# A change to a kernel

A Trainium2 kernel in raw Bass. Each change is traced through the code before it is run; then its result is given, and at the end why.

## The inputs

From the reference program:

~~~python
kernel_name = 'mk_flamingo_gated_d4_seqx_r4_97f1f4'
~~~

The reference program's inputs, by name, type and shape:

~~~text
x: float32 [2, 1024, 256]
ctx_1024: float32 [2, 77, 256]
mask_Bx1x1xS2_fk0: float32 [2, 1, 1, 77]
mask_BxS2_bf1: bool [2, 77]
mask_BxS2_bk0: bool [2, 77]
g_xattn: float32 [4]
g_ffn: float32 [4]
L0_xattn_Wq: float32 [256, 256]
L0_xattn_bq: float32 [256]
L0_xattn_Wk: float32 [256, 256]
L0_xattn_bk: float32 [256]
L0_xattn_Wv: float32 [256, 256]
L0_xattn_bv: float32 [256]
L0_xattn_Wo: float32 [256, 256]
L0_xattn_bo: float32 [256]
L0_ffn_routing_token: float32 [256]
L0_ffn_light_gamma: float32 [256]
L0_ffn_light_w1: float32 [256, 128]
L0_ffn_light_b1: float32 [128]
L0_ffn_light_w2: float32 [128, 256]
L0_ffn_light_b2: float32 [256]
L0_ffn_heavy_gamma: float32 [256]
L0_ffn_heavy_w1: float32 [256, 1024]
L0_ffn_heavy_b1: float32 [1024]
L0_ffn_heavy_w2: float32 [1024, 256]
L0_ffn_heavy_b2: float32 [256]
L1_xattn_g_x: float32 [256]
L1_xattn_b_x: float32 [256]
L1_xattn_g_l: float32 [256]
L1_xattn_b_l: float32 [256]
L1_xattn_Wq: float32 [256, 1024]
L1_xattn_Wkv: float32 [256, 2048]
L1_xattn_Wout: float32 [1024, 256]
L1_xattn_g_o: float32 [256]
L1_xattn_b_o: float32 [256]
L1_ffn_w1: float32 [1024, 256]
L1_ffn_conv_w: float32 [1024, 1, 3]
L1_ffn_conv_b: float32 [1024]
L1_ffn_w2: float32 [256, 1024]
L2_xattn_Wq: float32 [256, 256]
L2_xattn_bq: float32 [256]
L2_xattn_Wk: float32 [256, 256]
L2_xattn_bk: float32 [256]
L2_xattn_Wv: float32 [256, 256]
L2_xattn_bv: float32 [256]
L2_xattn_Wo: float32 [256, 256]
L2_xattn_bo: float32 [256]
L2_ffn_wg: float32 [8, 256]
L2_ffn_bg: float32 [8]
L2_ffn_Wgate: float32 [8, 1024, 256]
L2_ffn_Wup: float32 [8, 1024, 256]
L2_ffn_Wdown: float32 [8, 256, 1024]
L3_xattn_ln_x_g: float32 [256]
L3_xattn_ln_x_b: float32 [256]
L3_xattn_ln_l_g: float32 [256]
L3_xattn_ln_l_b: float32 [256]
L3_xattn_q_gamma: float32 [64]
L3_xattn_k_gamma: float32 [64]
L3_xattn_W_q: float32 [256, 256]
L3_xattn_W_kv: float32 [256, 512]
L3_xattn_W_out: float32 [256, 256]
L3_xattn_b_out: float32 [256]
L3_ffn_ln1_w: float32 [256]
L3_ffn_ln1_b: float32 [256]
L3_ffn_w_qkv: float32 [256, 768]
L3_ffn_w_proj: float32 [256, 256]
L3_ffn_ln2_w: float32 [256]
L3_ffn_ln2_b: float32 [256]
L3_ffn_gate_w: float32 [256, 8]
L3_ffn_gate_b: float32 [8]
L3_ffn_w1: float32 [8, 256, 1024]
L3_ffn_w2: float32 [8, 1024, 256]
~~~

## The kernel

This version passes the check below. Parts that the changes do not touch are left out, as marked.

~~~python
from contextlib import ExitStack
import concourse.bass as bass
from concourse import mybir
import numpy as np
P = 128
B, S, D = 2, 1024, 256
TOK = B * S
KD = D // P
NT = S // P
TT = TOK // P
CH = 512
NC = TOK // CH
CT = CH // P
SC = 77
# ... lines 15 to 29 left out
    def add(self, ins):
        self.n += 1
        ins.then_inc(self.sem, 1)
    def wait(self, passed=None):
        if passed is None:
            self.eng.wait_ge(self.sem, self.base + self.n)
        else:
            pause(self.eng, self.sem, self.base + self.n, passed)
# ... lines 38 to 46 left out
class Consts:
    def __init__(self, nc):
        self.nc, self.taken = nc, []
    def semaphore(self, name):
        self.taken.append(self.nc.alloc_semaphore(name))
# ... lines 52 to 60 left out
def setup(nc, ctx, io):
    c = Consts(nc)
    def sb(name, shape, dt=F32):
        return ctx.enter_context(nc.sbuf_tensor(name, shape, dt))
# ... lines 65 to 75 left out
    io["slots_in"] = nc.dram_tensor("slots_in", (slot_tiles(2) * SLOTS, D), F32, kind="Internal").ap()
    io["slots_out"] = nc.dram_tensor("slots_out", (slot_tiles(2) * SLOTS, D), F32, kind="Internal").ap()
# ... lines 78 to 107 left out
def norm_stats(nc, dve, step, x, stats, mv, n, parts=P):
# ... lines 109 to 113 left out
def norm_apply(nc, dve, step, out, x, mv, rstd, std, n, parts=P):
# ... lines 115 to 120 left out
def plan16(n_kt, cross):
    units, look = 16, 2 if cross else 1
    paces = (2,) if cross else (2, 3, 3, 2, 2, 2, 2, 0)
    if cross:
        jobs = {(0, 0): [("q", 0, 2)], (2, 0): [("q", 0, 3)], (3, 0): [("xt", 1, 0)], (4, 0): [("xt", 1, 1), ("q", 1, 0)], (6, 0): [("q", 1, 1)],
                (8, 0): [("q", 1, 2), ("wo", 0, 0)], (9, 0): [("wo", 0, 1)], (10, 0): [("q", 1, 3)], (15, 0): [("wo", 1, 0)]}
        norm_at = 2
    else:
        jobs = {(5, 1): [("xt", 1, 0)], (5, 3): [("xt", 1, 1)], (5, 5): [("v", 1, 0)], (6, 1): [("v", 1, 1)], (6, 3): [("q", 1, 0)], (6, 5): [("k", 1, 0)],
# ... lines 130 to 135 left out
    events, slot, ring = [], 0, 0
    def job(kind, *at):
        nonlocal slot
        events.append((kind, slot, *at))
        slot += 1
    def maxima(u, steps):
        nonlocal ring
        for k in steps:
            events.append(("max", ring, u, k))
            ring += 2
# ... lines 146 to 197 left out
    at = {(e[2], e[3]): e[1] for e in events if e[0] == "scores"}
    return [(e[0], at[e[2], e[3]], e[2], e[3]) if e[0] == "values" else e for e in events]
def attention16(nc, c, name, x_in, x_out, w, gate, ctx_t=None, mask=None, ln=None, twice=False, slots=None):
    QUADS, RING, PROBS = 4, 3, 3
# ... lines 202 to 210 left out
    with ExitStack() as ctx:
        def sb(n, shape, dt=F32):
            return ctx.enter_context(nc.sbuf_tensor(f"{name}_{n}", shape, dt))
        slot_ps = ctx.enter_context(nc.psum_tensor(f"{name}_slot", [P, 4, 512], F32))
        ring = ctx.enter_context(nc.psum_tensor(f"{name}_ring", [P, RING, 512], F32))
# ... lines 216 to 226 left out
        Q, Qb = sb("Q", [P, QUADS, S]), sb("Qb", [P, QUADS, S], BF16)
        K, Kb = sb("K", [P, QUADS, nk]), sb("Kb", [P, QUADS, nk], BF16)
# ... lines 229 to 271 left out
        def _(pool):
# ... lines 273 to 285 left out
            if slots is not None:
                pool.dma_start(slots.rearrange("(n p) d -> p n d", p=P),
                               c.zeros[:].unsqueeze(1).broadcast_to([P, slots.shape[0] // P, D])).then_inc(c.cleared, 16)
# ... lines 289 to 292 left out
            for e in plan:
                if e[0] in ("q", "k"):
                    low_terms(*e)
                if e[0] == "kc":
                    pool.wait_ge(s["slot_done"], e[1] + 1)
                    pool.tensor_copy(Kb[:], K[:]).then_inc(s["low_ready"], 1)
# ... lines 299 to 305 left out
        def _(pe):
# ... lines 307 to 354 left out
            def maxima(r, u, k):
                b, q, h = parts_of(u)
                free_banks(r, 2)
                if k == 0:
                    pe.wait_ge(s["low_ready"], max(low_at["q", b, q], low_at["kc" if cross else ("k", b, q)]))
                for t in (range(4) if cross else [k // 4]):
                    at = h * CH + t * P
                    for e in range(2):
                        j = 2 * (k % 2 if cross else k // 2 % 2) + e
                        rows = slice(32 * j, 32 * j + 32)
                        bank = ring[:, (r + e) % RING, :]
                        out, keys = (bank[:, t * P:t * P + SC], slice(b * SC, b * SC + SC)) if cross else (bank, slice(k % 2 * CH, k % 2 * CH + CH))
                        last = nc.tensor.matmul(out, Qb[rows, q, at:at + P], Kb[rows, q, keys], start=True, stop=True, tile_position=(32 * j, 0))
                last.then_inc(s["max_psum"], 1)
# ... lines 369 to 374 left out
            def scores(m, u, i):
# ... lines 376 to 380 left out
                at = b * SC if cross else i * P
                for j in range(4):
                    rows = slice(32 * j, 32 * j + 32)
                    last = nc.tensor.matmul(slot_ps[0:kw, (m + j // 2) % 2 * 2 + j % 2, :], K[rows, q, at:at + kw], Q[rows, q, h * CH:(h + 1) * CH],
# ... lines 385 to 408 left out
            for e in plan:
# ... lines 410 to 419 left out
                elif e[0] == "max":
                    maxima(*e[1:])
# ... lines 422 to 430 left out
        def _(act):
            def deviations(b):
                act.wait_ge(s["var_ready"], b * rounds + 1)
                nc.scalar.activation(std[:, b, :], mv[:, b, :, 1], ACT.Sqrt, bias=c.eps[:, 0:1]).then_inc(s["std_ready"], 1)
                if twice:
                    act.wait_ge(s["var_ready"], b * rounds + 2)
                    nc.scalar.activation(std2[:, b, :], var2[:, b, :], ACT.Sqrt, bias=c.eps[:, 0:1]).then_inc(s["std_ready"], 1)
            def context_keys(m):
                act.wait_ge(s["slot_ready"], m + 1)
                for q in range(QUADS):
                    ins = nc.scalar.activation(K[:, q, :], slot_ps[:, q // 3, q % 3 * nk:q % 3 * nk + nk], ACT.Identity, bias=bqk[:, 4 + q:5 + q])
                ins.then_inc(s["slot_done"], 1)
            def context_values(m):
                act.wait_ge(s["slot_ready"], m + 1)
                nc.scalar.activation(V[0:SC, :, 0, :], slot_ps[0:SC, m % 2 * 2:m % 2 * 2 + 2, :], ACT.Copy).then_inc(s["slot_done"], 1)
            def turn_x(m, b, k):
# ... lines 447 to 449 left out
                else:
                    ins = nc.scalar.activation(xT[:, k, :], s2[m % 2], ACT.Copy)
                ins.then_inc(s["slot_done"], 1)
            def project(kind, m, b, q):
                act.wait_ge(s["slot_ready"], m + 1)
                if kind == "q":
                    ins = nc.scalar.activation(Q[:, q, :], s2[m % 2], ACT.Identity, bias=bqk[:, q:q + 1], scale=0.25)
                else:
                    ins = nc.scalar.activation(K[:, q, :], s2[m % 2], ACT.Identity, bias=bqk[:, 4 + q:5 + q])
                ins.then_inc(s["slot_done"], 1)
            def project_values(m, b, half):
                act.wait_ge(s["slot_ready"], m + 1)
                nc.scalar.activation(V[:, b, 4 * half:4 * half + 4, :].rearrange("p t (h d) -> p (t h) d", d=32)[:, :, 0:16],
                                     s2[m % 2].rearrange("p (h d) -> p h d", d=16), ACT.Copy).then_inc(s["slot_done"], 1)
# ... lines 464 to 470 left out
            def keep_sums(u):
# ... lines 472 to 474 left out
                nc.scalar.activation(raw[u % 2][:], pv[:], ACT.Copy).then_inc(s["raw_ready"], 1)
            def project_out(m, b, half):
# ... lines 477 to 479 left out
                if gate is None:
                    ins = nc.scalar.activation(res[:], s2[m % 2], ACT.Copy)
                else:
                    ins = nc.scalar.activation(res[:], s2[m % 2], ACT.Copy, scale=c.gates[:, gate:gate + 1])
# ... lines 484 to 515 left out
        def _(dve):
            step, div = Tally(dve, s["norm_step"]), Tally(dve, s["div_step"])
            def statistics(b):
# ... lines 519 to 528 left out
                step.add(nc.vector.reciprocal(rstd[:, b, :], std[:, b, :]))
                step.wait()
                if twice:
# ... lines 532 to 535 left out
                    step.add(nc.vector.reciprocal(rstd2[:, b, :], std2[:, b, :]))
# ... lines 537 to 548 left out
            def maxima(r, u, k, seen):
                dve.wait_ge(s["max_psum"], seen)
                for e in range(2):
                    bank = ring[:, (r + e) % RING, :]
                    if cross:
                        j = 2 * (k % 2) + e
                        ins = nc.vector.tensor_reduce(W[:, u % W_BUFS, :, 32 * j + 16:32 * j + 17], bank.rearrange("p (t n) -> p t n", t=4)[:, :, 0:SC],
                                                      AX.X, ALU.max)
                    else:
                        col = k // 4 * 4 + 2 * (k // 2 % 2) + e
                        ins = nc.vector.tensor_reduce(halves[:, k % 2, col:col + 1], bank, AX.X, ALU.max)
                    ins.then_inc(s["ring_done"], 1)
            def turn(r, u):
# ... lines 562 to 571 left out
                at = slice(h * CH, (h + 1) * CH)
                nc.vector.scalar_tensor_tensor(Q[:, q, at], ring[:, r % RING, :], -1.0, Q[:, q, at], ALU.mult, ALU.add).then_inc(s["shifted"], 1)
                dve.wait_ge(s["shifted"], u + 1)
                dve.sem_inc(s["ring_done"], 1)
            def divide(u):
# ... lines 577 to 583 left out
                div.add(nc.vector.reciprocal(inv[:], turned[:].rearrange("p (c r) -> p c r", r=32)[:, :, 16]))
                div.wait()
                div.add(nc.vector.transpose(rsum[:], inv[:].unsqueeze(2).broadcast_to([P, CH // 32, 32])))
# ... lines 587 to 595 left out
            for e in plan:
# ... lines 597 to 606 left out
                elif e[0] == "max":
                    seen += 1
                    maxima(*e[1:], seen)
                elif e[0] == "turn":
                    turn(*e[1:])
                elif e[0] == "divide":
                    divide(e[1])
                elif e[0] == "wo":
# ... lines 615 to 623 stand in the diff
        nonlocal slot
        events.append((kind, slot, *at))
        slot += 1
    def maxima(n):
        nonlocal ring, n_max, n_turn
        for at, k, after in waiting[:n]:
            events.append(("max", ring, at, k, n_max))
            ring, n_max = ring + 2, n_max + 1
            if after is not None:
                events.append(("tops", n_turn, at, *after))
                ready.append((n_turn, at, *after))
                n_turn += 1
        del waiting[:n]
    def turn(n):
        for at in ready[:n]:
            job("turn", *at)
        del ready[:n]
    def sums(at, h):
        nonlocal ring
        events.append(("sums", ring, at, h))
        ring += 1
    def steps(at, ts, after):
        ks = [k for t in ts for k in (2 * t, 2 * t + 1)] + [2 * NT + t // 4 for t in ts[::4]]
        return [(at, k, after if k == ks[-1] else None) for k in ks]
    def close(at, h):
        if at % pairs == pairs - 1:
            events.append(("close", None, at // pairs * 2 + h))
    events += [("cnorm", None), ("norm", None, 0)]
    job("cx")
    events.append(("norm", None, 1))
    job("xt", 0)
# ... lines 655 to 661 stand in the diff
    maxima(8)
    turn(1)
    for at in range(phases):
        more = at + 1 < phases
# ... lines 666 to 681 stand in the diff
                    if h and left > 0:
                        maxima(1)
                        left -= 1
                else:
                    for kt in (2 * g - 2, 2 * g - 1):
                        events.append(("value", None, at, h, kt))
                    if left > 0:
                        maxima(1)
# ... lines 690 to 702 stand in the diff
                    if left > 0:
                        maxima(1)
                        left -= 1
                if at == 0 and g == 4:
                    job("xt", 2 + h)
                if at == 0 and g == 2:
                    events.append(("norm", None, 2 + h))
                if g == 2 and 1 <= at <= 2:
                    events.append(("bias", None, 2 * at - 2 + h))
        assert not waiting and not ready
    end = (phases - 1, 1)
    events.append(("value", None, *end, NT))
    sums(*end)
    job("wo", *end)
    close(*end)
    return events
def cross64(nc, c, name, x_in, x_out, w_qkv, w_o, gate, ctx_in, mask, mask_t, ln, rms=None, out_ln=None, out_b=None):
    PAIRS = w_qkv.shape[0]
    U = B * PAIRS
    n_keys = S + SC
    KT = NT + 1
# ... lines 724 to 726 left out
    CW = 96
    plan = plan64(PAIRS, rms is not None)
    jobs = [e for e in plan if e[0] in ("cx", "xt", "q", "k", "c", "qs", "ks", "cs", "v")]
    projected = {e[0:1] + e[2:]: n + 1 for n, e in enumerate(jobs)}
    slot_of = {e[0:1] + e[2:]: e[1] for e in jobs}
# ... lines 732 to 735 left out
    with ExitStack() as ctx:
        def sb(n, shape, dt=F32):
            return ctx.enter_context(nc.sbuf_tensor(f"{name}_{n}", shape, dt))
        x, lT = sb("x", [P, TT, D]), sb("lT", [P, KD, TOK])
        slots = ctx.enter_context(nc.psum_tensor(f"{name}_slots", [P, 4, 512], F32))
        ring = ctx.enter_context(nc.psum_tensor(f"{name}_ring", [P, RING, 512], F32))
# ... lines 742 to 744 left out
        cx = sb("cx", [SC, B, D])
# ... lines 746 to 748 left out
        power = sb("power", [P, S // 32])
        cstats, cmv, csize = sb("cstats", [SC, B, 6]), sb("cmv", [SC, B, 2]), sb("csize", [SC, B])
        cT = sb("cT", [P, KD, B * SC])
# ... lines 752 to 754 left out
        Q, K = [sb(f"Q{i}", [P, S]) for i in range(2)], [sb(f"K{i}", [P, KT * P]) for i in range(2)]
        V = [sb(f"V{i}", [P, KT, P]) for i in range(2)]
        Qb, Kb = [sb(f"Qb{i}", [P, S], BF16) for i in range(2)], [sb(f"Kb{i}", [P, n_keys], BF16) for i in range(2)]
# ... lines 758 to 766 left out
        mask_in, mask_col = sb("mask_in", [1, B * SC], U8), sb("mask_col", [SC, B], U8)
        mrow, mcol = sb("mrow", [P, B, 4, SC], BF16), sb("mcol", [P, B])
        ob = sb("ob", [P, D])
        rest = [(wo, w_o), (ob, row_tile(out_b if out_ln is None else out_ln[1], P))]
        if out_ln is not None:
            og = sb("og", [P, D])
            ostats, omv = sb("ostats", [P, CT, 6]), sb("omv", [P, CT, 2])
            osize, olean = sb("osize", [P, CT]), sb("olean", [P, CT])
            rest.append((og, row_tile(out_ln[0], P)))
# ... lines 776 to 782 stand in the diff
                 "cvar_ready csize_ready var_ready size_ready pool_step xn_ready proj_done slot_done0 slot_done1 q_ready k_ready kc_ready qb_ready kb_ready kcb_ready "
                 "max_psum ring_done top_ready turn_step w_ready turn_psum score_psum value_done pool_added raw_ready sums_ready div_step root_turned root_ready root_step "
                 "wo_psum acc_ready close_step ovar_ready olean_ready acc_normed bias_added scaled stored dve_step")
        s = {n: c.semaphore(f"{name}_{n}") for n in names.split()}
        x_loaded, out_ready = [[c.semaphore(f"{name}_{n}{i}") for i in range(NC)] for n in ("x_loaded", "out_ready")]
# ... lines 788 to 800 left out
        def _(sp):
# ... lines 802 to 806 left out
            sp.dma_start(cx[:], ctx_in.rearrange("(b p) d -> p b d", p=SC)).then_inc(s["c_loaded"], 16)
# ... lines 808 to 810 left out
            sp.dma_start(mask_in[:], mask.rearrange("b n -> (b n)").unsqueeze(0)).then_inc(s["mask_loaded"], 16)
# ... lines 812 to 825 left out
        def _(pool):
            for i in range(2):
                pool.memset(V[i][:, NT, :], 0.0).then_inc(s["rows_set"], 1)
                pool.memset(K[i][:, n_keys:], 0.0).then_inc(s["rows_set"], 1)
# ... lines 830 to 832 left out
            if rms is not None:
                pool.memset(sq[2][:], 0.0).then_inc(s["rows_set"], 1)
            step = Tally(pool, s["pool_step"])
            step.add(pool.memset(power[:], -0.5))
            step.wait()
            if rms is not None:
                pool.wait_ge(s["rest_loaded"], n_rest)
                step.add(pool.tensor_scalar(gam[:, 0:1], gam[:, 0:1], 0.125, None, ALU.mult))
# ... lines 841 to 843 left out
                return pool.tensor_scalar(to, to, -1.0, None, ALU.mult)
            def norm(n):
                pool.wait_ge(s["var_ready"], n + 1)
                step.add(pool.tensor_scalar(size[:, n, :], mv[:, n, :, 1], 1.0 + EPS, EPS * EPS, ALU.mult, ALU.add))
                step.wait()
# ... lines 849 to 860 stand in the diff
                if out_ln is not None:
                    pool.tensor_scalar(og[:], og[:], c.gates[:, gate:gate + 1], None, ALU.mult).then_inc(s["gates_ready"], 1)
            def add_bias(n):
                pool.wait_ge(s["gates_ready"], 2 if out_ln is not None else 1)
                pool.wait_ge(s["xn_ready"], n + 1)
                chunk = x[:, n * CT:(n + 1) * CT, :]
                pool.tensor_tensor(chunk, chunk, ob[:].unsqueeze(1).broadcast_to([P, CT, D]), ALU.add).then_inc(s["bias_added"], 1)
            def close(n):
# ... lines 869 to 872 left out
                step.add(pool.tensor_tensor(osize[:], osize[:], power[:, 0:CT], ALU.pow))
# ... lines 874 to 878 left out
                pool.tensor_tensor(part, part, og[:].unsqueeze(1).broadcast_to([P, CT, D]), ALU.mult).then_inc(s["scaled"], 1)
# ... lines 880 to 882 left out
            for e in plan:
# ... lines 884 to 887 left out
                elif e[0] == "cnorm":
                    pool.wait_ge(s["cvar_ready"], 1)
                    step.add(pool.tensor_scalar(csize[:], cmv[:, :, 1], EPS, None, ALU.add))
                    step.wait()
# ... lines 892 to 899 stand in the diff
                    m, at, h, kt = e[1:]
                    n = item(at, h, kt)
                    g = 2 * at + h
                    if kt == 1:
# ... lines 904 to 914 left out
        def _(pe):
            pe.wait_ge(s["rows_set"], rows_total)
            def turn_context(m):
                out = slot_free(pe, m)
                pe.wait_ge(s["cx_ready"], 1)
                for k in range(KD):
                    for b in range(B):
                        last = nc.tensor.transpose(out[:, k * CH + b * P:k * CH + b * P + SC], cx[:, b, k * P:(k + 1) * P], c.ident[0:SC, 0:SC])
# ... lines 923 to 930 left out
            def project(kind, m, at):
# ... lines 932 to 943 left out
                elif kind in ("qs", "ks", "cs"):
                    j = "qkc".index(kind[0])
                    slot_used(pe, slot_of[kind[0], at])
                    for cols in ([slice(0, CW)] if kind == "cs" else [slice(0, HALF), slice(HALF, S)]):
                        last = nc.tensor.matmul(out[:, cols], c.half64[:], sq[j][:, cols], start=True, stop=True)
                elif kind == "c":
                    if at == 0:
                        slot_used(pe, slot_of["cx",])
                    here = slice(b * SC, (b + 1) * SC)
                    for k in range(KD):
                        nc.tensor.matmul(out[:, 0:SC], wi[:, 1, k, :], cT[:, k, here], start=k == 0, stop=k == KD - 1)
                    for k in range(KD):
                        last = nc.tensor.matmul(out[0:SC, CH:CH + P], cT[:, k, here], wi[:, 2, k, :], start=k == 0, stop=k == KD - 1)
# ... lines 957 to 962 left out
            def max_step(u, at, k, seen):
                t, h = divmod(k, 2)
                i = at % 2
                if k == 0:
                    if rms is None:
                        for kind in ("q", "k"):
                            slot_used(pe, slot_of[kind, at])
                    else:
                        for n in ("qb_ready", "kb_ready"):
                            pe.wait_ge(s[n], at + 1)
                if t == NT:
                    pe.wait_ge(s["kcb_ready"], at + 1)
# ... lines 975 to 978 left out
                if t < NT:
                    for e in range(2):
                        d = slice(64 * e, 64 * e + 64)
                        last = nc.tensor.matmul(ring[:, (u + e) % RING, :], Qb[i][d, t * P:(t + 1) * P], Kb[i][d, h * CH:(h + 1) * CH],
                                                start=True, stop=True, tile_position=(64 * e, 0))
                else:
                    for e in range(2):
                        d = slice(64 * e, 64 * e + 64)
                        out = ring[:, (u + e) % RING, :].rearrange("p (t n) -> p t n", t=4)[:, :, 0:SC]
                        nc.tensor.matmul(out, ones_b[d, :], mrow[d, at // PAIRS, :, :], start=True, stop=False, tile_position=(64 * e, 0))
                    for n in range(4):
                        for e in range(2):
                            d = slice(64 * e, 64 * e + 64)
                            last = nc.tensor.matmul(ring[:, (u + e) % RING, n * P:n * P + SC], Qb[i][d, (4 * h + n) * P:(4 * h + n + 1) * P],
                                                    Kb[i][d, S:n_keys], start=False, stop=n == 3, tile_position=(64 * e, 0))
                last.then_inc(s["max_psum"], 1)
            def turn(m, n, lo, hi):
                out = slot_free(pe, m)
                pe.wait_ge(s["w_ready"], n + 1)
                for t in range(lo, hi):
# ... lines 999 to 1002 left out
            def score(m, at, h, kt):
                i = at % 2
                if h == 0 and kt == 0:
                    for n in ("q_ready", "k_ready"):
                        pe.wait_ge(s[n], at + 1)
                if h == 0 and kt == NT:
                    pe.wait_ge(s["kc_ready"], at + 1)
                out = slot_free(pe, m)
                for e in range(2):
                    d = slice(64 * e, 64 * e + 64)
                    nc.tensor.matmul(out[:, e * HALF:(e + 1) * HALF], K[i][d, kt * P:(kt + 1) * P], Q[i][d, h * HALF:(h + 1) * HALF],
# ... lines 1014 to 1017 left out
                for e in range(2):
                    d = slice(64 * e, 64 * e + 64)
# ... lines 1020 to 1050 left out
            for e in plan:
# ... lines 1052 to 1057 left out
                elif e[0] == "turn":
                    m, n, at, lo, hi = e[1:]
                    turn(m, n, lo, hi)
# ... lines 1061 to 1068 left out
                elif e[0] in ("q", "k", "c", "qs", "ks", "cs", "v"):
                    project(*e)
        @block.scalar
        def _(act):
# ... lines 1073 to 1080 left out
            def keep_context(m):
                act.wait_ge(s["ln_loaded"], 16)
                act.wait_ge(s["proj_done"], projected["cx",])
                for k in range(KD):
                    for b in range(B):
                        ins = nc.scalar.activation(cT[:, k, b * SC:(b + 1) * SC], s2[m % 2][:, k * CH + b * P:k * CH + b * P + SC], ACT.Identity,
# ... lines 1087 to 1094 left out
            def evacuate(kind, m, at):
                ps, i = s2[m % 2], at % 2
                act.wait_ge(s["proj_done"], projected[kind, at])
                if rms is not None and kind in ("q", "k", "c"):
                    j = "qkc".index(kind)
                    cols = slice(0, SC) if kind == "c" else slice(0, S)
                    nc.scalar.activation(raw_in[j][:, cols], ps[:, cols], ACT.Copy)
                    ins = nc.scalar.activation(sq[j][:, cols], ps[:, cols], ACT.Square, scale=0.125)
                    if kind == "c":
                        ins = nc.scalar.activation(V[i][0:SC, NT, :], ps[0:SC, CH:CH + P], ACT.Copy)
                elif kind == "q":
                    nc.scalar.activation(Q[i][:], ps, ACT.Copy, scale=0.125).then_inc(s["q_ready"], 1)
                    ins = nc.scalar.activation(Qb[i][:], ps, ACT.Copy, scale=0.125)
                elif kind == "k":
                    nc.scalar.activation(K[i][:, 0:S], ps, ACT.Copy).then_inc(s["k_ready"], 1)
                    ins = nc.scalar.activation(Kb[i][:, 0:S], ps, ACT.Copy)
                elif kind == "c":
                    nc.scalar.activation(K[i][:, S:n_keys], ps[:, 0:SC], ACT.Copy).then_inc(s["kc_ready"], 1)
                    nc.scalar.activation(Kb[i][:, S:n_keys], ps[:, 0:SC], ACT.Copy).then_inc(s["kcb_ready"], 1)
                    ins = nc.scalar.activation(V[i][0:SC, NT, :], ps[0:SC, CH:CH + P], ACT.Copy)
# ... lines 1115 to 1131 stand in the diff
                    part = acc[:, n * CT + t, :]
                    ins = nc.scalar.activation(part, part, ACT.Identity, scale=osize[:, t:t + 1], bias=olean[:, t:t + 1])
                ins.then_inc(s["acc_normed"], 1)
            def exponentials(m, at, h, kt):
# ... lines 1136 to 1149 left out
            for e in plan:
                if e[0] == "score":
                    exponentials(*e[1:])
                elif e[0] == "turn":
                    m, n, at, lo, hi = e[1:]
                    cols = slice(lo * P, hi * P)
                    act.wait_ge(s["turn_psum"], n + 1)
                    nc.scalar.activation(shift[at % 2][:, cols], s2[m % 2][:, cols], ACT.Copy).then_inc(slot_done[m % 2], 1)
                elif e[0] == "norm":
                    normalise(e[2])
                elif e[0] == "cx":
                    keep_context(e[1])
                elif e[0] == "xt":
                    keep_x(*e[1:])
# ... lines 1164 to 1170 stand in the diff
        def _(dve):
            step, turn_step, div = Tally(dve, s["dve_step"]), Tally(dve, s["turn_step"]), Tally(dve, s["div_step"])
            root_step, closing = Tally(dve, s["root_step"]), Tally(dve, s["close_step"])
            step.add(nc.vector.memset(mcol[:], -1e30))
# ... lines 1175 to 1188 left out
            def masks():
                dve.wait_ge(s["mask_loaded"], 32)
                step.wait()
                for e in range(2):
                    ins = nc.vector.tensor_scalar(mrow[64 * e:64 * e + 1], mask_in[:].rearrange("p (b n) -> p b n", b=B).unsqueeze(2).broadcast_to([1, B, 4, SC]),
                                                  1e30, -1e30, ALU.mult, ALU.add)
                ins.then_inc(s["mrow_ready"], 1)
                nc.vector.tensor_scalar(mcol[0:SC, :], mask_col[:], 1e30, -1e30, ALU.mult, ALU.add).then_inc(s["mrow_ready"], 1)
# ... lines 1197 to 1205 left out
                ins.then_inc(s["var_ready"], 1)
            def turn_roots(kind, m, at):
                j = ("qs", "ks", "cs").index(kind)
                dve.wait_ge(s["proj_done"], projected[kind, at])
# ... lines 1210 to 1223 stand in the diff
                    dve.wait_ge(s["top_ready"], len([e for e in turns if e[2] < at]))
                dve.wait_ge(s["max_psum"], seen + 1)
                for e in range(2):
                    bank = ring[:, (u + e) % RING, :]
                    if t < NT:
                        ins = nc.vector.tensor_reduce(tops[:, e * NT + t, h:h + 1], bank, AX.X, ALU.max)
                    else:
                        ins = nc.vector.tensor_reduce(tops[:, e * NT + 4 * h:e * NT + 4 * h + 4, 2:3],
                                                      bank.rearrange("p (t n) -> p t n", t=4)[:, :, 0:SC], AX.X, ALU.max)
                    ins.then_inc(s["ring_done"], 1)
            def turn(n, at, lo, hi, used):
                tiles = [a.rearrange("p (e t) k -> p e t k", e=2)[:, :, lo:hi, :] for a in (tops[:], W[:])]
                high = top[:].rearrange("p (e t) -> p e t", e=2)[:, :, lo:hi]
# ... lines 1237 to 1250 left out
            def divide(u, at, h):
# ... lines 1252 to 1258 left out
                div.add(nc.vector.reciprocal(inv[:], turned[:].rearrange("p (c r) -> p c r", r=32)[:, :, 0]))
                div.wait()
                div.add(nc.vector.transpose(bank, inv[:].unsqueeze(2).broadcast_to([P, HALF // 32, 32])))
# ... lines 1262 to 1275 left out
            def close(n, m):
# ... lines 1277 to 1290 left out
                if n == NC - 1:
                    dve.wait_ge(s["gates_ready"], 2)
                    dve.wait_ge(s["acc_normed"], n + 1)
                    nc.vector.tensor_tensor(part, part, og[:].unsqueeze(1).broadcast_to([P, CT, D]), ALU.mult).then_inc(s["scaled"], 1)
# ... lines 1295 to 1299 left out
            for e in plan:
# ... lines 1301 to 1303 left out
                    norm(e[2])
                    if e[2] == 1:
                        masks()
                elif e[0] == "cx":
                    apply_context()
# ... lines 1309 to 1315 stand in the diff
                elif e[0] == "tops":
                    turn(*e[1:], used)
                elif e[0] == "value" and e[4] == NT:
                    keep_raw(e[2], e[3])
                elif e[0] == "sums":
# ... lines 1321 to 1326 left out
def normed(nc, ctx, c, name, x_in, mode="plain", ln=None, outs=(), token=None, keep_xn=False):
    keep = Kept()
    def sb(n, shape, dt=F32):
        return ctx.enter_context(nc.sbuf_tensor(f"{name}_{n}", shape, dt))
    keep.x = x = sb("x", [P, TT, D])
    with ExitStack() as inner:
        def tmp(n, shape, dt=F32):
# ... lines 1334 to 1336 left out
        if mode == "rms":
# ... lines 1338 to 1365 left out
        def _(dve):
            step = Tally(dve, s["step"])
            for n in range(NC):
                ts = range(n * CT, (n + 1) * CT)
                cols = slice(n * CT, (n + 1) * CT)
# ... lines 1371 to 1378 left out
                step.add(nc.vector.reciprocal(rstd[:, cols], std[:, cols]))
# ... lines 1380 to 1389 left out
                if mode == "twice":
# ... lines 1391 to 1397 left out
                    step.add(nc.vector.reciprocal(rstd[:, cols], scale[:, cols]))
# ... lines 1399 to 1403 left out
                if mode == "rms":
# ... lines 1405 to 1417 left out
                    step.add(nc.vector.reciprocal(scale[:, cols], scale[:, cols]))
# ... lines 1419 to 1423 left out
                else:
# ... lines 1425 to 1429 left out
                    step.add(nc.vector.reciprocal(scale[:, cols], size[:, cols]))
# ... lines 1431 to 1448 left out
        def _(act):
            if n_cst:
                act.wait_ge(s["cst_loaded"], 16 * n_cst)
            def root(n):
                cols = slice(n * CT, (n + 1) * CT)
                act.wait_ge(s["var_ready"], n + 1)
                nc.scalar.activation(std[:, cols], mv[:, cols, 1], ACT.Sqrt, bias=c.eps[:, 0:1]).then_inc(s["std_ready"], 1)
                if mode == "twice":
                    act.wait_ge(s["sq_ready"], n + 1)
                    nc.scalar.activation(scale[:, cols], mv[:, cols, 1], ACT.Sqrt, bias=c.eps[:, 0:1]).then_inc(s["len_ready"], 1)
                if mode == "rms":
                    act.wait_ge(s["sq_ready"], n + 1)
                    nc.scalar.activation(scale[:, cols], size[:, cols], ACT.Sqrt).then_inc(s["len_ready"], 1)
            root(0)
            for n in range(NC):
                if n + 1 < NC:
                    root(n + 1)
                act.wait_ge(s["turned_ready"], n + 1)
                for i, (dst, off) in enumerate(outs):
                    for k in range(KD):
                        d = dst[:, k, n * CH:(n + 1) * CH]
                        if ln is None:
                            nc.scalar.activation(d, turned[:, n, k, :], ACT.Copy)
                        elif off:
                            nc.scalar.activation(d, turned[:, n, k, :], ACT.Identity, scale=lnw[:, k, 0:1], bias=lnw[:, k, 1:2])
                        else:
                            nc.scalar.activation(d, turned[:, n, k, :], ACT.Copy, scale=lnw[:, k, i:i + 1])
    return keep
def route_tokens(nc, ctx, c, name, route, scratch):
    n_iter, k_eff = 50, min(256 * 9.0 / 8.0, S)
    log_k = float(np.log(np.float32(k_eff)))
    def keep(n, shape, dt=F32):
        return ctx.enter_context(nc.sbuf_tensor(f"{name}_{n}", shape, dt))
    t_col, t_all = keep("t_col", [P, P]), keep("t_all", [P, TOK])
    e_col, before = keep("e_col", [P, TT]), keep("before", [P, 2 * S])
    with ExitStack() as inner:
        def tmp(n, shape, dt=F32):
# ... lines 1486 to 1499 left out
        def wide(v):
            return v[:].unsqueeze(2).broadcast_to([P, B, NT])
# ... lines 1502 to 1535 left out
        def _(dve):
# ... lines 1537 to 1543 left out
            with dve.Fori(0, n_iter - 1) as i:
                dve.wait_ge(s["na_ready"], i + 1)
                nc.vector.tensor_tensor(sbm[:], r3, wide(na), ALU.min).then_inc(s["loop_step"], 1)
                nc.vector.tensor_tensor(top[:], best_all[:], na[:], ALU.min).then_inc(s["loop_step"], 1)
                dve.wait_ge(s["loop_step"], i * 2 + 2)
                nc.vector.tensor_tensor(sbm[:], sbm[:], wide(top), ALU.subtract).then_inc(s["sbm_ready"], 1)
# ... lines 1550 to 1556 left out
            tail.add(nc.vector.tensor_tensor(t3, r3, wide(na), ALU.subtract))
# ... lines 1558 to 1564 left out
    t_col, t_all, e_col, before = scores
# ... lines 1566 to 1582 left out
def ffn0(nc, c, name, x_in, x_out, gate, io):
    DH = io["l0_w1h"].shape[1]
    MH = DH // P
    with ExitStack() as ctx:
        def sb(n, shape, dt=F32):
            return ctx.enter_context(nc.sbuf_tensor(f"{name}_{n}", shape, dt))
# ... lines 1589 to 1652 left out
        def _(dve):
# ... lines 1654 to 1656 left out
            with dve.Fori(0, NC) as n:
# ... lines 1658 to 1662 left out
                nc.vector.tensor_tensor(yh[:], out_h[:], b2h[:].unsqueeze(1).broadcast_to([P, CT, D]), ALU.add).then_inc(s["out_free"], 1)
# ... lines 1664 to 1673 left out
def ffn1(nc, c, name, x_in, x_out, gate, io):
    DH = io["l1_w1"].shape[1]
    MH = DH // P
    with ExitStack() as ctx:
        def sb(n, shape, dt=F32):
            return ctx.enter_context(nc.sbuf_tensor(f"{name}_{n}", shape, dt))
# ... lines 1680 to 1750 left out
        def _(act):
            act.wait_ge(s["row_ps"], 1)
            act.wait_ge(s["tern_ready"], 2)
            nc.scalar.activation(row[:].rearrange("p b n -> p (b n)"), outf, ACT.Copy, scale=mean[:, 0:1]).then_inc(s["row_ready"], 1)
# ... lines 1755 to 1846 left out
def moe(nc, c, name, x_in, x_out, gate, top, io, w, ln=None, base=None):
# ... lines 1848 to 1858 left out
    with ExitStack() as ctx:
        def sb(n, shape, dt=F32):
            return ctx.enter_context(nc.sbuf_tensor(f"{name}_{n}", shape, dt))
# ... lines 1862 to 1877 left out
        at, at_row = sb("at", [P, top, TT]), sb("at_row", [P, top, TT], U32)
# ... lines 1879 to 1907 left out
        def _(sp):
# ... lines 1909 to 1912 left out
            def load(first, i):
                sp.dma_start(xg[i][:], slots_in[bass.ds(first, SLOTS), :].rearrange("(t p) d -> p t d", p=P)).then_inc(s[f"xg_loaded{i}"], 16)
            def store(first, i):
                sp.dma_start(slots_out[bass.ds(first, SLOTS), :].rearrange("(t p) d -> p t d", p=P), y[i][:]).then_inc(s[f"y_stored{i}"], 16)
# ... lines 1917 to 2047 left out
        def _(dve):
# ... lines 2049 to 2070 left out
            if top > 1:
                nc.vector.tensor_tensor(wt[:], lg[:], lead[:].unsqueeze(2).broadcast_to([P, TT, E]), ALU.subtract).then_inc(s["shift_ready"], 1)
# ... lines 2073 to 2187 left out
def kernel(**inputs):
# ... lines 2189 to 2195 left out
    for n, v in arrays.items():
        v = np.ascontiguousarray(v)
        feed[f"in_{n}"] = v
        io[n] = nc.dram_tensor(f"in_{n}", v.shape, mybir.dt.from_np(v.dtype), kind="ExternalInput").ap()
    io["out"] = nc.dram_tensor("out_0", (TOK, D), F32, kind="ExternalOutput").ap()
    for i in range(8):
        io[f"x{i}"] = nc.dram_tensor(f"x_{i}", (TOK, D), F32, kind="Internal").ap()
# ... lines 2203 to 2207 left out
def program(nc, io):
    with ExitStack() as ctx:
        c = setup(nc, ctx, io)
        io["scratch"] = nc.dram_tensor("scratch", (TT, P), F32, kind="Internal").ap()
# ... lines 2212 to 2225 left out
        cross64(nc, c, "l3x", io["x5"], io["x6"], io["l3_qkv"], io["l3_wo"], 3, io["ctx"], io["mask3"], io["mask3_t"], io["l3_ln"],
                    rms=io["l3_gam"], out_b=io["l3_bo"])
# ... lines 2228 to 2280 left out
~~~

## The check

Each version is built for the chip and then run in the instruction-level simulator with its race detector on. The run must end, and the outputs must be finite and agree with the reference within bounds. A version can fail by a data race, a semaphore race, a deadlock, NaN or inf, wrong values, a read of memory that it has not written, or a refusal by the build. The simulator fills memory that was never written with NaN and refuses most reads of bytes that still belong to an earlier tile.

## Change 1, to the kernel above

~~~diff
--- before.py
+++ after.py
@@ -615,9 +615,9 @@
                     add_residual(*e[1:])
 def plan64(pairs, rms):
     phases = B * pairs
-    jobs = {0: ["q", "k", "c"], 1: ["qs", "ks", "cs"] if rms else [], 2: ["v"]}
-    first = 2 if rms else 1
-    caps = ((4, 2, 2 if rms else 4, 4, 2), (3, 2, 3, 4, 0) if rms else (2, 2, 3, 2, 0))
+    jobs = {(0, 0): ["q", "k"], (0, 1): ["c", "qs", "ks", "cs"]} if rms else {(0, 0): ["q"], (0, 1): ["c"], (1, 0): ["k"]}
+    jobs[2, 1] = ["v"]
+    caps = ((4, 2, 4, 4, 2), (3, 2, 3, 4, 0) if rms else (2, 2, 3, 2, 0))
     events, slot, ring, n_max, n_turn = [], 0, 0, 0, 0
     waiting, ready = [], []
     def job(kind, *at):
@@ -655,7 +655,8 @@
     job("xt", 1)
     for kind in ("q", "k", "c") + (("qs", "ks", "cs") if rms else ()):
         job(kind, 0)
-    events += [("root", None, kind, 0) for kind in ("qs", "ks", "cs") if rms]
+    if rms:
+        events += [("root", None, 0), ("low", None, 0)]
     waiting += steps(0, range(0, 4), (0, 4)) + steps(0, range(4, NT), (4, NT))
     maxima(4)
     job("v", 0)
@@ -666,16 +667,23 @@
         for h in range(2):
             last = (at, 0) if h else (at - 1, 1)
             for g in range(5):
-                if h == 0 and g == first and more:
+                if h == 0 and g == 2 and more:
                     waiting += steps(at + 1, range(NT), (0, NT))
                 left, due = caps[h][g], len(ready)
                 for kt in range(2 * g, min(2 * g + 2, NT + 1)):
                     events.append(("score", slot, at, h, kt))
                     slot += 1
-                    maxima(min(left, 1))
-                    left -= 1
+                    if not (rms and h == 0 and g == 2):
+                        maxima(min(left, 1))
+                        left -= 1
                 if g == 1 and last[0] >= 0:
                     sums(*last)
+                if h == 0 and more:
+                    for kind in jobs.get((g, 0), ()):
+                        job(kind, at + 1)
+                        if g == 0 and left > 0:
+                            maxima(1)
+                            left -= 1
                 if g == 0:
                     if last[0] >= 0:
                         events.append(("value", None, *last, NT))
@@ -690,13 +698,15 @@
                         left -= 1
                 turn(due)
                 if h == 0 and more:
-                    for kind in jobs.get(g, ()):
+                    if g == 1 and rms:
+                        events.append(("root", None, at + 1))
+                    if g == 2 and rms:
+                        events.append(("low", None, at + 1))
+                    for kind in jobs.get((g, 1), ()):
                         job(kind, at + 1)
-                        if left > 0 and kind != "c":
+                        if left > 0:
                             maxima(1)
                             left -= 1
-                    if g == 1 and rms:
-                        events += [("root", None, kind, at + 1) for kind in jobs[1]]
                 if g == 3 and last[0] >= 0:
                     job("wo", *last)
                     close(*last)
@@ -776,7 +786,8 @@
         if rms is not None:
             gam = sb("gam", [P, 2])
             raw_in, sq = [[sb(f"{n}{j}", [P, wide]) for j, wide in enumerate((S, S, CW))] for n in ("raw_in", "sq")]
-            root = [sb(f"root{j}", [P, wide // 32]) for j, wide in enumerate((S, S, CW))]
+            root = sb("root", [P, (2 * S + CW) // 32])
+            root_at = [slice(0, S // 32), slice(S // 32, 2 * S // 32), slice(2 * S // 32, (2 * S + CW) // 32)]
             rest.append((gam, rms))
         n_rest, rows_total = 16 * len(rest), 8 if rms is not None else 7
         names = ("c_loaded ln_loaded rest_loaded mask_loaded rows_set mrow_ready gates_ready w_loaded0 w_loaded1 cx_ready "
@@ -849,12 +860,6 @@
                 step.add(pool.tensor_tensor(size[:, n, :], size[:, n, :], power[:, 0:CT], ALU.pow))
                 step.wait()
                 lean_out(lean[:, n, :], mv[:, n, :, 0], size[:, n, :]).then_inc(s["size_ready"], 1)
-            def roots(kind, at):
-                j = ("qs", "ks", "cs").index(kind)
-                pool.wait_ge(s["root_turned"], 3 * at + j + 1)
-                step.add(pool.tensor_scalar(root[j][:], sq[j][:].rearrange("p (c r) -> p c r", r=32)[:, :, 0], 1e-16, None, ALU.max))
-                step.wait()
-                pool.tensor_tensor(root[j][:], root[j][:], power[:, 0:root[j].shape[1]], ALU.pow).then_inc(s["root_ready"], 1)
             def set_gates():
                 pool.wait_ge(s["rest_loaded"], n_rest)
                 pool.tensor_scalar(ob[:], ob[:], c.gates[:, gate:gate + 1], None, ALU.mult).then_inc(s["gates_ready"], 1)
@@ -892,8 +897,6 @@
                     pool.tensor_tensor(csize[:], csize[:], power[0:SC, 0:B], ALU.pow).then_inc(s["csize_ready"], 1)
                 elif e[0] == "norm":
                     norm(e[2])
-                elif e[0] == "root":
-                    roots(e[2], e[3])
                 elif e == ("score", slot_of[0, 0, 0], 0, 0, 0):
                     set_gates()
                 elif e[0] == "score" and e[4] > 0:
@@ -1115,17 +1118,19 @@
                 else:
                     ins = nc.scalar.activation(V[i][:, 0:NT, :].rearrange("p t d -> p (t d)"), ps, ACT.Copy)
                 ins.then_inc(slot_done[m % 2], 1)
-            def keep_low(kind, at):
+            def roots(at):
+                act.wait_ge(s["root_turned"], 3 * at + 3)
+                for j in range(3):
+                    ins = nc.scalar.activation(root[:, root_at[j]], sq[j][:].rearrange("p (c r) -> p c r", r=32)[:, :, 0], ACT.Sqrt)
+                ins.then_inc(s["root_ready"], 1)
+            def keep_low(at):
                 i = at % 2
-                if kind == "qs":
-                    act.wait_ge(s["q_ready"], at + 1)
-                    nc.scalar.activation(Qb[i][:], Q[i][:], ACT.Copy).then_inc(s["qb_ready"], 1)
-                elif kind == "ks":
-                    act.wait_ge(s["k_ready"], at + 1)
-                    nc.scalar.activation(Kb[i][:, 0:S], K[i][:, 0:S], ACT.Copy).then_inc(s["kb_ready"], 1)
-                else:
-                    act.wait_ge(s["kc_ready"], at + 1)
-                    nc.scalar.activation(Kb[i][:, S:n_keys], K[i][:, S:n_keys], ACT.Copy).then_inc(s["kcb_ready"], 1)
+                act.wait_ge(s["q_ready"], at + 1)
+                nc.scalar.activation(Qb[i][:], Q[i][:], ACT.Copy).then_inc(s["qb_ready"], 1)
+                act.wait_ge(s["k_ready"], at + 1)
+                nc.scalar.activation(Kb[i][:, 0:S], K[i][:, 0:S], ACT.Copy).then_inc(s["kb_ready"], 1)
+                act.wait_ge(s["kc_ready"], at + 1)
+                nc.scalar.activation(Kb[i][:, S:n_keys], K[i][:, S:n_keys], ACT.Copy).then_inc(s["kcb_ready"], 1)
             def close(n):
                 act.wait_ge(s["olean_ready"], n + 1)
                 for t in range(CT):
@@ -1164,7 +1169,9 @@
                 elif e[0] in ("q", "k", "c", "v"):
                     evacuate(*e)
                 elif e[0] == "root":
-                    keep_low(e[2], e[3])
+                    roots(e[2])
+                elif e[0] == "low":
+                    keep_low(e[2])
                 elif e[0] == "close" and out_ln is not None:
                     close(e[2])
         @block.vector
@@ -1210,14 +1217,20 @@
                 nc.vector.transpose(sq[j][:], s2[m % 2][:, 0:sq[j].shape[1]]).then_inc(slot_done[m % 2], 1)
                 slot_used(dve, m)
                 dve.sem_inc(s["root_turned"], 1)
-            def roots(kind, at):
-                j, i = ("qs", "ks", "cs").index(kind), at % 2
-                lo, n = (S, SC) if kind == "cs" else (0, S)
-                dve.wait_ge(s["root_ready"], 3 * at + j + 1)
-                root_step.add(nc.vector.transpose(sq[j][:], root[j][:].unsqueeze(2).broadcast_to([P, root[j].shape[1], 32])))
+            def roots(at):
+                i = at % 2
+                dve.wait_ge(s["root_ready"], at + 1)
+                root_step.add(nc.vector.tensor_scalar(root[:], root[:], 1e-8, None, ALU.max))
                 root_step.wait()
-                nc.vector.scalar_tensor_tensor((Q if kind == "qs" else K)[i][:, lo:lo + n], raw_in[j][:, 0:n], gam[:, min(j, 1):min(j, 1) + 1], sq[j][:, 0:n],
-                                               ALU.mult, ALU.mult).then_inc(s[("q_ready", "k_ready", "kc_ready")[j]], 1)
+                root_step.add(nc.vector.reciprocal(root[:], root[:]))
+                root_step.wait()
+                for j in range(3):
+                    lo, n = (S, SC) if j == 2 else (0, S)
+                    wide = sq[j].shape[1] // 32
+                    root_step.add(nc.vector.transpose(sq[j][:], root[:, root_at[j]].unsqueeze(2).broadcast_to([P, wide, 32])))
+                    root_step.wait()
+                    nc.vector.scalar_tensor_tensor((K if j else Q)[i][:, lo:lo + n], raw_in[j][:, 0:n], gam[:, min(j, 1):min(j, 1) + 1], sq[j][:, 0:n],
+                                                   ALU.mult, ALU.mult).then_inc(s[("q_ready", "k_ready", "kc_ready")[j]], 1)
             def max_step(u, at, k, seen):
                 t, h = divmod(k, 2)
                 if k == 0 and at:
@@ -1309,7 +1322,7 @@
                 elif e[0] in ("qs", "ks", "cs"):
                     turn_roots(*e)
                 elif e[0] == "root":
-                    roots(e[2], e[3])
+                    roots(e[2])
                 elif e[0] == "max":
                     used = e[1] + 2
                     max_step(*e[1:])
~~~

### Trace

1. The diff, hunk by hunk.
 - plan64 head: `jobs` is keyed by (g, 0) and (g, 1), and the first row of `caps` becomes (4, 2, 4, 4, 2). For rms, q and k move ahead of the values.
 - Opening: three `root` events per phase become one `root` plus one `low`.
 - Phase loop: `waiting += steps(at + 1, ...)` always at g == 2. The score loop skips maxima when rms, h == 0 and g == 2. The (g, 0) jobs come after the scores.
 - After `turn(due)`: `root` at g == 1, `low` at g == 2, then the (g, 1) jobs, with maxima after c as well.
 - `root` becomes one SBUF buffer [P, 67] with three slices.
 - Pool: `roots` and its dispatch are removed, with its wait on `root_turned`.
 - ScalarE: new `roots(at)` (Sqrt, counts `root_ready`). `keep_low(at)` writes all three low copies and counts `qb_ready`, `kb_ready`, `kcb_ready`.
 - VectorE: `roots(at)` clamps, takes reciprocals, transposes and multiplies. Its dispatch is changed.

2. Shapes of `root`. S // 32 = 32, and CW // 32 = 3, so the slices are 0:32, 32:64 and 64:67, and (2·1024 + 96) // 32 = 67. For j = 2, `sq[2]` is [P, 96] and `wide` is 3; the transpose input is [P, 3, 32]. All 67 columns are written by the three Sqrt activations before the clamp reads them. Shapes are consistent.

3. Is `root` overwritten while VectorE still reads it? ScalarE's `roots(at + 1)` waits `root_turned` >= 3·(at+1) + 3. VectorE raises that only after its own `roots(at)`, where each transpose of `root` is followed by `root_step.wait()`. That line closes the overwrite.

4. Are `raw_in` and `sq` overwritten early, now that q(at+1) comes sooner? ScalarE's `evacuate` of q(at+1) follows `keep_low(at)` on the same queue. `keep_low` waited `q_ready`, `k_ready` and `kc_ready` >= at + 1, which are attached to the last readers, the `scalar_tensor_tensor`s. The Trainium skill on PSUM says that an increment attached to an engine instruction fires on its completion. No overlap here.

5. Does ScalarE read `sq` in `roots` before the VectorE transpose has written it? `turn_roots` does `slot_used(dve, m)` before `dve.sem_inc(s["root_turned"], 1)`, and ScalarE waits for all three. The `root_ready` increment sits on the third activation, and ScalarE's queue is strict FIFO by the same skill page. The clamp at 1e-8 before the reciprocal keeps a zero norm finite, and the reciprocal of max(sqrt(v), 1e-8) equals the old max(v, 1e-16) then power -0.5.

6. The removed Pool block carried the wait on `root_turned` and the `power` operand for the roots. ScalarE now has that wait, and `power` is still used by `norm` and `cnorm`. The `gam` scaling stays on Pool; its ordering with VectorE's read lies in lines left out.

7. Plan order is next, since PE, ScalarE, VectorE and Pool each walk `plan`. The question is whether a step of phase at+1 can be emitted before the `low` event that frees it. PE's `max_step` at k == 0 does `pe.wait_ge(s[n], at + 1)` on `qb_ready` and `kb_ready`, and both are counted only by ScalarE's `keep_low`.

8. The opening run with NT = 8. `steps(0, range(0, 4), (0, 4))` gives 8 + 1 = 9 entries, and so does the second half, 18 in all. `maxima(4)` and `maxima(8)` take 12. The ninth has `after`, so `ready` gets turn 0, which `turn(1)` emits. Six entries are left, the last with after (4, 8).

9. Phase 0, h = 0, g = 0: left = 4, due = 0. The scores kt 0 and 1 take two. Jobs q and k (phase 1) take two more, so left = 0. Then c, qs, ks and cs follow without maxima. g = 1: left = 2, due = `len(ready)` = 0, and the two scores take the last two. The eighteenth appends turn 1 to `ready`, after `due` was read, so `turn(0)` emits nothing. The `root` event of phase 1 follows.

10. Phase 0, h = 0, g = 2: `waiting` gets the 18 steps of phase 1, left = 4 and due = 1. The score loop skips both `maxima` and the decrement, so left stays 4. The (2, 0) jobs do not exist. The else branch runs `for kt in (2 * g - 2, 2 * g - 1)`: value 2, then value 3, and after the loop `if left > 0: maxima(1)` emits ("max", phase 1, k = 0). Only then `turn(due)` emits turn 1 of phase 0, and after it ("low", None, 1).
 Order: score 4, score 5, value 2, value 3, max(1, 0), turn n = 1, low 1, v, max(1, 1).
 The guard in the score loop keeps the new steps back there, but the `if left > 0` after the value loop has no such guard.

11. The old plan for comparison: caps gave 2 at g = 2, the score loop used them, and `keep_low` of phase 1 had already been placed at g == 1 as the `root` event. Hence the old PE wait was on an earlier event.

12. Execution at that point. PE reaches max(1, 0) and waits `qb_ready` >= 2. Its value is 1, from the opening `low`. PE is in order, so its `turn(m, 1, 4, 8)` stands behind this wait.
 ScalarE ignores max events. After its exponentials it comes to the turn event: `act.wait_ge(s["turn_psum"], n + 1)` with n = 1, so >= 2. `turn_psum` is counted by PE's `turn`, which has run once. `keep_low(1)`, the only source of the second `qb_ready` count, stands behind this wait on ScalarE.
 PE waits for ScalarE's `low`, and ScalarE waits for PE's `turn`. That is a closed cycle.

13. Can another engine break it? VectorE's `roots(1)` completes, since `root` is before g = 2, but besides its own `root_step` it counts only `q_ready`, `k_ready` and `kc_ready`. Its max(1, 0) waits `max_psum`, which PE cannot raise. Pool counts neither semaphore. PE's dispatch of max lies in lines 1052 to 1057, left out; the printed loop `for e in plan` and the `turn` branch show plan order.

14. Is the case reached? `cross64` for l3x is called with `rms=io["l3_gam"]`, so rms is true. phases = B · pairs is at least 2, so `more` holds at at = 0. In later phases the single turn (0, 8) is emitted in h = 1, so `ready` is empty at h = 0, g = 2, and PE's early wait would merely stall. Phase 0 alone closes the cycle, on every schedule.

15. The data paths examined are ordered, and their arithmetic agrees with the old. The fault is in the plan: one of the phase-1 maxima, max(1, 0), precedes both phase 0's second turn and phase 1's `low`. Forecast: PE and ScalarE wait for each other in phase 0 of l3x, and the run does not end.

Verdict before the run: it deadlocks (chance of passing: 5 in 100).

### Result

The version deadlocked.

~~~text
DeadlockException: Deadlock detected!
simulate(): machine quiescent with 18 timeline(s) still parked — deadlock:
  core 0 I-14876: parked on SemWait { wait: SyncWait { sync_type: semaphore, id: 117, ant_name: Some("l3x_proj_done"), wait_mode: sem_ge_imm, wait_value: Some(17), wait_reg: None }, receive_overhead_ns: 0 }
  core 0 I-14938: parked on SemWait { wait: SyncWait { sync_type: semaphore, id: 113, ant_name: Some("l3x_var_ready"), wait_mode: sem_ge_imm, wait_value: Some(3), wait_reg: None }, receive_overhead_ns: 35 }
  core 0 I-15382: parked on SemWait { wait: SyncWait { sync_type: semaphore, id: 123, ant_name: Some("l3x_qb_ready"), wait_mode: sem_ge_imm, wait_value: Some(2), wait_reg: None }, receive_overhead_ns: 12 }
  core 0 I-16511: parked on SemWait { wait: SyncWait { sync_type: semaphore, id: 131, ant_name: Some("l3x_turn_psum"), wait_mode: sem_ge_imm, wait_value: Some(2), wait_reg: None }, receive_overhead_ns: 8 }
[cut]
~~~

## Trying a fix

Steps 10 and 12 found it: `l3x_qb_ready` awaiting 2 is PE at max(1, 0); `l3x_turn_psum` awaiting 2 is ScalarE before `low`. The message is cut. `low` must precede those maxima; moving it behind the g == 2 scores keeps the change's maxima after the values.

~~~diff
--- before.py
+++ after.py
@@ -680,4 +680,6 @@
                     sums(*last)
                 if h == 0 and more:
+                    if g == 2 and rms:
+                        events.append(("low", None, at + 1))
                     for kind in jobs.get((g, 0), ()):
                         job(kind, at + 1)
@@ -701,6 +703,4 @@
                     if g == 1 and rms:
                         events.append(("root", None, at + 1))
-                    if g == 2 and rms:
-                        events.append(("low", None, at + 1))
                     for kind in jobs.get((g, 1), ()):
                         job(kind, at + 1)
~~~

ScalarE reaches `low` before turn 1, needing only VectorE's `roots(1)`, whose event lies in g == 1, so PE's wait for 2 can end. The maxima count is unchanged: at least 19 places for 18 steps before the last group, so the plan's assertion holds. No `low` write newly meets an unread buffer. The remaining risk is a second fault in later phases, such as a race around `root` or `sq`, or a left-out wait, that the deadlock hid. Chance of passing: 80 in 100.

The patched version passed the check.

The run confirms that the deadlock is gone and that it hid no second fault the check can see; the patched version was not run on a chip. The patch cures the fault by order in the plan, with every cap and maximum kept. It gives up the change's place for `low`: ScalarE now waits for VectorE's roots before phase 0's second turn. The try's "`low` must precede those maxima" is too strict: a plan that emits phase 0's second turn ahead of them also breaks the cycle.

## Why change 1 failed

The deciding rule comes from the code: PE, ScalarE, VectorE and Pool each walk the same `plan` in order and block at their waits, so the event that produces a count must not stand behind anything that itself waits for the consumer's engine to get past that count. Before the change the low copies were made at the `root` events of g == 1, ahead of the first maxima of the next phase.

A chip would hang too: the cycle depends on no timing, and the Trainium skill's page on hangs names unsatisfiable semaphore waits as a cause.

The trace in hindsight. The forecast was right. Step 10 decided it by running g == 2 by hand, and step 12 closed the cycle. Step 13 rested on the left-out dispatch of max on TensorE; the parked `l3x_qb_ready` wait settles that likely reading. Step 6 left the order of the `gam` scaling against VectorE's read to unprinted lines; the patched version keeps that arrangement and passed the simulator. Steps 3 to 5 concern data paths whose code the patch leaves unchanged.

To carry over. When a change to a shared event plan moves the event that produces a semaphore count, list the events between its old and new place on each engine, and check that no consumer emitted earlier blocks an instruction the producer's engine waits for first. Check every loop that can emit the consumer, not only the one given a guard.
